# A change to a kernel

A Trainium2 kernel in raw Bass. Each change is traced through the code before it is run; then its result is given, and at the end why.

## The inputs

From the reference program:

~~~python
kernel_name = 'mk_conv_attn_hybrid_d2_conv_nchw512_r4_4c7895'
~~~

The reference program's inputs, by name, type and shape:

~~~text
x: float32 [4, 128, 16, 16]
L0_conv_wq: float32 [16, 128]
L0_conv_bq: float32 [16]
L0_conv_wk: float32 [16, 128]
L0_conv_bk: float32 [16]
L0_conv_wv: float32 [128, 128]
L0_conv_bv: float32 [128]
L0_conv_gamma: float32 [1]
L1_attn_Wk: float32 [128, 128]
L1_attn_Wq: float32 [128, 128]
L1_attn_Wv: float32 [128, 128]
L1_ffn_gate_w: float32 [8, 128]
L1_ffn_w1: float32 [8, 512, 128]
L1_ffn_b1: float32 [8, 512]
L1_ffn_w2: float32 [8, 128, 512]
L1_ffn_b2: float32 [8, 128]
~~~

## The kernel

This version passes the check below. Parts that the changes do not touch are left out, as marked.

~~~python
import numpy as np
import concourse.bass as bass
from concourse import mybir
from concourse.alu_op_type import AluOpType as ALU
from contextlib import ExitStack
B, C, H, W = 4, 128, 16, 16
TOK = H * W
T = B * TOK
HALF = T // 2
NHALF = T // HALF
C8 = C // 8
QK = 2 * C8
HEADS, DK = 8, 16
E, HID = 8, 512
MT = HID // 128
K2N = 2
K8 = W // K2N
WQ, W4 = 4, 4
TILES = HALF // 128
# ... lines 20 to 25 stand in the diff
    ACT = mybir.ActivationFunctionType
    AX = mybir.AxisListType
    comb_rows_dram = nc.dram_tensor("comb_rows", (NHALF, E, HALF), f32, kind="Internal").ap()
    with ExitStack() as ctx:
        def sb(name, shape, dt=f32):
            return ctx.enter_context(nc.sbuf_tensor(name, shape, dt))
        def sem(name):
            return ctx.enter_context(nc.semaphore(name))
        cst = sb("cst", [128, CONSTS])
        ident, avg, cen = cst[:, ID0:ID0 + 128], cst[:, AVG0:AVG0 + 128], cst[:, CEN0:CEN0 + 128]
        ones_par = cst[:, ONE0:ONE0 + 64].rearrange("p (g c) -> p g c", g=2)
        row16 = cst[:, ROW0:ROW0 + 1]
        index = cst[:, INDEX0:INDEX0 + E]
        convw_sb = sb("convw_sb", [128, QK + C])
        convb_sb = sb("convb_sb", [96 + C8, 1])
        bv_sb = sb("bv_sb", [128, C])
        gamma_sb = sb("gamma_sb", [128, 1])
        attw_sb = sb("attw_sb", [128, 5 * 128])
# ... lines 44 to 50 stand in the diff
        x_sb = sb("x_sb", [128, T])
        t1 = sb("t1", [128, T])
        t2 = x_sb
        xn = sb("xn", [128, T])
        dev = sb("dev", [128, T])
        sq = sb("sq", [128, T])
        table = sb("table", [1, 1])
        room = sb("room", [128, 8192])
        combB = room[:, 0:4096].rearrange("p (e t) -> p e t", e=E)
        G = room[:, 4096:4096 + GR * HALF].rearrange("p (g t) -> p g t", g=GR)
        part = room[:, 6144:7168].rearrange("p (s t) -> p s t", s=2)
        A = room[:, 0:2048].rearrange("p (k w v) -> p w k v", k=K8, w=W)
        S = room[:, 2048:4096].rearrange("p (q w k v) -> p q w k v", q=WQ, w=W4, k=K8)
# ... lines 64 to 66 left out
        nv, ny = (sb(n, [128, 2, TILES]) for n in ("nv", "ny"))
        half_power, euler = (sb(n, [128, TILES]) for n in ("half_power", "euler"))
        cmax = sb("cmax", [128, WQ, W4 * K8])
        csum = sb("csum", [128, WQ, W4, K8])
        crcp = sb("crcp", [128, WQ, W4, K8])
        g_top = sb("g_top", [128, TILES, 8])
        g_at = sb("g_at", [128, TILES, 8], mybir.dt.uint32)
        g_oh1 = sb("g_oh1", [128, TILES, E])
        g_oh2 = sb("g_oh2", [128, TILES, E])
        g_gap, g_exp, g_sum, g_rcp = (sb(n, [128, TILES]) for n in ("g_gap", "g_exp", "g_sum", "g_rcp"))
        comb = sb("comb", [128, NHALF, TILES, E])
        combT = room[0:E, 7168:8192]
# ... lines 79 to 97 stand in the diff
        convb_in, bv_in, czero, tzero = sem("convb_in"), sem("bv_in"), sem("czero"), sem("tzero")
        convw_in, attw_in, cst_in = sem("convw_in"), sem("attw_in"), sem("cst_in")
        w1_in, w2_in = [sem(f"w1_in{e}") for e in range(E)], [sem(f"w2_in{s}") for s in range(2)]
        w1h_ready, w1l_ready = sem("w1h_ready"), sem("w1l_ready")
        proj_done, cq_ready, ck_ready = sem("proj_done"), sem("cq_ready"), sem("ck_ready")
        vT_done, vT_ready, energy_done = sem("vT_done"), sem("vT_ready"), sem("energy_done")
        cmax_ready, shifted, exp_ready = sem("cmax_ready"), sem("shifted"), sem("exp_ready")
        csum_ready, crcp_ready, A_ready = sem("csum_ready"), sem("crcp_ready"), sem("A_ready")
        conv_done, t1_ready = sem("conv_done"), sem("t1_ready")
        table_loaded = sem("table_loaded")
        centered, dev_ready, sq_ready = sem("centered"), sem("dev_ready"), sem("sq_ready")
        var_done, spread_done, rstd_ready, xn_ready = sem("var_done"), sem("spread_done"), sem("rstd_ready"), sem("xn_ready")
        qkv_done, act_kq_ready, dve_kq_ready = sem("qkv_done"), sem("act_kq_ready"), sem("dve_kq_ready")
        v_done, v_ready, vzero = sem("v_done"), sem("v_ready"), sem("vzero")
        raw_done, max_ready = sem("raw_done"), sem("max_ready")
        nmT_done, nmT_ready = sem("nmT_done"), sem("nmT_ready")
        score_done, prob_ready, paired, pv_done = sem("score_done"), sem("prob_ready"), sem("paired"), sem("pv_done")
        sums_done = sem("sums_done")
        rcp_ready, att_ready, t2_ready = sem("rcp_ready"), sem("att_ready"), sem("t2_ready")
        logits_done, x2h_ready, x2l_ready = sem("logits_done"), sem("x2h_ready"), sem("x2l_ready")
        gstep, gap_ready, gexp_ready, comb_ready = sem("gstep"), sem("gap_ready"), sem("gexp_ready"), sem("comb_ready")
        onehot_ready, gsum_ready, grcp_ready = sem("onehot_ready"), sem("gsum_ready"), sem("grcp_ready")
# ... lines 120 to 126 stand in the diff
        def cols(p):
            return slice(p * HALF, (p + 1) * HALF)
        RAW_BANKS = [(4, 5), (6, 7)]
        SCORE_BANKS = [[(0, 1), (2, 3)], [(0, 1), (4, 5)], [(2, 3), (0, 1)], [(4, 5), (2, 3)]] + 4 * [[(4, 5), (6, 7)]]
        PV_BANK = [6, 0, 4, 4]
        SUM_BANK = [7, 1, 5, 5]
# ... lines 133 to 141 stand in the diff
        FIRST_KQ, SECOND_KQ = (6, 7, 4, 1), ((3, 0), (2, 0), (1, 0), (3, TOK))
        KQ_BANK = (4, 5, 6, 7)
        V_BANK = [1, 4]
        WARM_BANK = [3, 4, 0, 1]
# ... lines 146 to 162 stand in the diff
        def paired_by(u, s):
            return 2 * sum(PAIRED[:u]) + s + 1
        def raw_slot(n):
            r = n - RAW0
# ... lines 167 to 173 stand in the diff
        def _(sp):
            for p in range(NHALF):
                sp.dma_start(x_sb[:, cols(p)], x_in[:, cols(p)]).then_inc(x_in_s[p], 16)
            sp.dma_start(cst[:, :], consts).then_inc(cst_in, 16)
            sp.dma_start(attw_sb[:, :], attw).then_inc(attw_in, 16)
            for e in range(2):
                sp.dma_start(w1raw[e][:, :], w1[:, e * HID:(e + 1) * HID]).then_inc(w1_in[e], 16)
            sp.dma_start(gate_sb[:, :], gate).then_inc(cst_in, 16)
            sp.dma_start(b2_sb[:, :], b2).then_inc(cst_in, 16)
            sp.dma_start(b1_sb[:, :], b1).then_inc(cst_in, 16)
# ... lines 184 to 193 left out
            for e in range(2, E):
                sp.dma_start(w1raw[e][:, :], w1[:, e * HID:(e + 1) * HID]).then_inc(w1_in[e], 16)
            for n in range(2):
                half = slice(n * E // 2, (n + 1) * E // 2)
                sp.dma_start(w2_sb[:, half, :], w2[:, half, :]).then_inc(w2_in[n], 16)
            for p in range(NHALF):
                comb_everywhere(p, 0)
                comb_everywhere(p, 1)
            for p in range(NHALF):
                sp.wait_ge(acc_done, E * (p + 1))
                sp.dma_start(out[:, cols(p)], t2[:, cols(p)]).then_inc(out_sent, 16)
            sp.wait_ge(out_sent, 16 * NHALF)
        @block.gpsimd
        def _(pool):
# ... lines 208 to 215 stand in the diff
                nc.gpsimd.tensor_tensor(a, a, crcp[:, q].unsqueeze(3).broadcast_to([128, W4, K8, W]), ALU.mult)\
                    .then_inc(A_ready, 1)
            def low_weights(e):
                pool.wait_ge(w1h_ready, e + 1)
# ... lines 220 to 226 stand in the diff
                j = slice(2 * s, 2 * s + 2)
# ... lines 228 to 235 stand in the diff
                    pool.wait_ge(acc_done, k)
                nc.gpsimd.tensor_tensor(t2[:, cols(p)], t2[:, cols(p)], part[:, s, :], ALU.add).then_inc(acc_done, 1)
            def rstd(n):
                pool.wait_ge(nv_ready, n + 1)
                if n >= 2:
                    pool.wait_ge(spread_done, n - 1)
                k = len(norm_tiles(n))
                nc.gpsimd.tensor_tensor(ny[:, n % 2, 0:k], nv[:, n % 2, 0:k], half_power[:, 0:k], ALU.pow)\
                    .then_inc(rstd_ready, 1)
            def gate_exp(p):
# ... lines 246 to 258 left out
            rstd(4)
            for n in range(STEPS):
                for p in range(NHALF):
                    if n == GATING[p] + G_EXP:
                        gate_exp(p)
                if n == NORM + 2:
                    rstd(5)
                if n in SCORES:
                    for s in range(2):
# ... lines 268 to 276 stand in the diff
            act.dma_start(convw_sb[:, :], convw).then_inc(convw_in, 16)
            act.dma_start(convb_sb[:, :], convb).then_inc(convb_in, 16)
            act.dma_start(bv_sb[:, :], bv.partition_broadcast(128)).then_inc(bv_in, 16)
            act.dma_start(gamma_sb[:, :], gamma.partition_broadcast(128)).then_inc(bv_in, 16)
            act.wait_ge(tzero, 1)
            nc.scalar.activation(table[0:1, 0:1], table[0:1, 0:1], ACT.Exp).then_inc(table_loaded, 1)
            act.wait_ge(convb_in, 16)
            act.wait_ge(czero, 1)
            for p in range(NHALF):
# ... lines 286 to 289 left out
                nc.scalar.activation(ck[32:32 + C8, pair, :], PS[32:32 + C8, p, 0:TOK].rearrange("c (b n) -> c b n", b=2),
# ... lines 291 to 296 left out
            def norm_square(n):
                c = NORM_COLS[n]
                act.wait_ge(centered, n + 1)
                nc.scalar.activation(sq[:, c], PS[:, CEN_BANK[n], 0:c.stop - c.start], ACT.Square).then_inc(sq_ready, 1)
            def norm_dev(n):
                c = NORM_COLS[n]
                nc.scalar.activation(dev[:, c], PS[:, CEN_BANK[n], 0:c.stop - c.start], ACT.Copy).then_inc(dev_ready, 1)
            def high_weights(e):
                act.wait_ge(w1_in[e], 16)
# ... lines 306 to 317 stand in the diff
                    nc.scalar.activation(kT[g][:, c], src, ACT.Copy).then_inc(act_kq_ready, 1)
                else:
                    nc.scalar.activation(qT[g][:, c], src, ACT.Identity, bias=row16).then_inc(act_kq_ready, 1)
            def first_heads(n):
                act.wait_ge(qkv_done, n + 1)
                heads_out(n, PS[:, FIRST_KQ[n], 0:TOK], NORM_COLS[0])
            def second_heads(n):
                act.wait_ge(qkv_done, 4 + n + 1)
                bank, c = SECOND_KQ[n]
                heads_out(n, PS[:, bank, c:c + TOK], NORM_COLS[1])
            def other_heads(n):
                act.wait_ge(qkv_done, 8 + n + 1)
# ... lines 330 to 337 stand in the diff
                    nc.scalar.activation(dst[:, :, 48 * par:48 * par + DK], src[:, :, DK * par:DK * (par + 1)], ACT.Copy)\
                        .then_inc(v_ready, 1)
            def exps(u, s):
# ... lines 341 to 356 stand in the diff
            conv_exp(1)
            high_weights(0)
            high_weights(1)
            for q in range(2, WQ):
                conv_exp(q)
            for e in range(2, E):
                high_weights(e)
            for n in range(2):
                norm_square(n)
# ... lines 366 to 382 left out
            other_heads(0)
            load_table(ACT.Gelu)
            other_heads(1)
            for n in range(STEPS):
                if n in SCORES:
                    for s in range(2):
                        exps(SCORES[n], s)
                gelu(n)
                for h in HEADS_AT.get(n, ()):
# ... lines 392 to 398 stand in the diff
                if n == NORM:
                    norm_square(5)
                    norm_dev(5)
        @block.vector
        def _(dve):
            nc.vector.memset(table[0:1, 0:1], 0.0).then_inc(tzero, 1)
            dve.wait_ge(convb_in, 16)
            dve.wait_ge(czero, 1)
            for p in range(NHALF):
# ... lines 408 to 411 left out
                nc.vector.tensor_scalar(ck[0:C8, pair, :], PS[0:C8, p, 0:TOK].rearrange("c (b n) -> c b n", b=2),
# ... lines 413 to 418 left out
            def shift(q):
# ... lines 420 to 423 left out
                nc.vector.tensor_tensor(S[:, q].rearrange("p w k v -> p (w k) v"), e,
                                        cmax[:, q].unsqueeze(2).broadcast_to([128, W4 * K8, W]),
                                        ALU.subtract).then_inc(shifted, 1)
# ... lines 427 to 444 left out
            def conv_add(n):
                c, b = NORM_COLS[n], NORM_COLS[n].start // TOK
                k = (c.stop - c.start) // TOK
# ... lines 448 to 450 left out
                nc.vector.scalar_tensor_tensor(
                    t1[:, c].rearrange("p (b n) -> p b n", b=k), PS[:, 4 + b:4 + b + k, 0:TOK],
# ... lines 453 to 470 left out
                nc.vector.tensor_tensor(xn[:, c], dev[:, c], PS[:, VAR_BANK[n], 0:c.stop - c.start],
                                        ALU.mult).then_inc(xn_ready, 1)
            def heads_out(n):
                g = n // 2
                dve.wait_ge(qkv_done, n + 1)
                src, c = PS[:, FIRST_KQ[n], 0:TOK], NORM_COLS[0]
                if n % 2 == 0:
                    nc.vector.tensor_copy(kT[g][:, c], src).then_inc(dve_kq_ready, 1)
                else:
# ... lines 480 to 492 stand in the diff
                for g in range(2):
                    dve.wait_ge(nmT_done, 2 * b + g + 1)
                    nc.vector.tensor_tensor(kT[g][:, tok], kT[g][:, tok], PS[:, NMT_BANK[b][g], 0:TOK], ALU.add)\
                        .then_inc(nmT_ready, 1)
            def max_rows():
                for g in range(2):
                    dve.wait_ge(nmT_done, 4 + g + 1)
                    nc.vector.tensor_tensor(kT[g][:, cols(1)], kT[g][:, cols(1)], PS[:, 4 + g, :], ALU.add)\
                        .then_inc(nmT_ready, 1)
            def attend(b):
                tok = slice(b * TOK, (b + 1) * TOK)
                dve.wait_ge(sums_done, 2 * (b + 1))
                nc.vector.reciprocal(att[:, b % 2, :], PS[:, SUM_BANK[b], 0:TOK]).then_inc(rcp_ready, 1)
                dve.wait_ge(rcp_ready, b + 1)
                dve.wait_ge(pv_done, 2 * (b + 1))
                nc.vector.tensor_tensor(att[:, b % 2, :], PS[:, PV_BANK[b], 0:TOK], att[:, b % 2, :], ALU.mult)\
# ... lines 509 to 515 left out
            def low_x2(n):
                c = NORM_COLS[n]
                dve.wait_ge(x2h_ready, n - 2)
                nc.vector.tensor_tensor(x2l[:, c], xn[:, c], x2h[:, c].bitcast(f32), ALU.subtract)\
                    .then_inc(x2l_ready, 1)
            def spread(v):
                return v.unsqueeze(2).broadcast_to([128, TILES, E])
            def top_logits(p):
                dve.wait_ge(logits_done, p + 1)
                for t in range(TILES):
                    last = nc.vector.max(g_top[:, t, :], PS[:, GATE_BANK[p], t * E:(t + 1) * E])
                then(last)
            def top_experts(p):
                for t in range(TILES):
                    last = nc.vector.max_index(g_at[:, t, :], g_top[:, t, :], PS[:, GATE_BANK[p], t * E:(t + 1) * E])
                then(last)
                nc.vector.tensor_tensor(g_gap[:, :], g_top[:, :, 1], g_top[:, :, 0], ALU.subtract)\
                    .then_inc(gap_ready, 1)
                for k, onehot in enumerate((g_oh1, g_oh2)):
                    nc.vector.tensor_tensor(onehot[:, :, :], index.unsqueeze(1).broadcast_to([128, TILES, E]),
                                            spread(g_at[:, :, k]), ALU.is_equal).then_inc(onehot_ready, 1)
            def top_weights(p):
                dve.wait_ge(gexp_ready, p + 1)
                dve.wait_ge(onehot_ready, 2 * (p + 1))
                nc.vector.tensor_scalar(g_sum[:, :], g_exp[:, :], 1.0, None, ALU.add).then_inc(gsum_ready, 1)
                then(nc.vector.tensor_tensor(g_oh2[:, :, :], g_oh2[:, :, :], spread(g_exp[:, :]), ALU.mult))
                dve.wait_ge(gsum_ready, p + 1)
                nc.vector.reciprocal(g_rcp[:, :], g_sum[:, :]).then_inc(grcp_ready, 1)
                then(nc.vector.tensor_tensor(g_oh1[:, :, :], g_oh1[:, :, :], g_oh2[:, :, :], ALU.add))
                dve.wait_ge(grcp_ready, p + 1)
                nc.vector.tensor_tensor(comb[:, p], g_oh1[:, :, :], spread(g_rcp[:, :]), ALU.mult)\
                    .then_inc(comb_ready, 1)
# ... lines 548 to 557 stand in the diff
                if k >= 2:
                    dve.wait_ge(acc_done, k - 1)
                nc.vector.scalar_tensor_tensor(part[:, k % 2, :], PS[:, Y_BANK[k % 2], :], b2_sb[:, k % E:k % E + 1],
                                               combB[:, k % E, :], ALU.add, ALU.mult).then_inc(part_ready, 1)
            for n in range(3):
                conv_add(n)
            norm_variance(0)
            norm_variance(1)
            norm_out(0)
            norm_out(1)
            for n in range(2, 4):
                heads_out(n)
            dve.wait_ge(vzero, 2)
# ... lines 571 to 591 left out
            for n in range(STEPS):
                if raw_slot(n):
                    raw_max(*raw_slot(n))
                if n == RAW0 + RAW_STEPS:
                    max_rows()
                if n in ATTENDS:
                    attend(ATTENDS[n])
                if n == NORM + 2:
                    norm_variance(5)
                if n == NORM + 3:
                    norm_out(5)
                    high_x2(5)
                    low_x2(5)
# ... lines 605 to 611 stand in the diff
                    if g == G_LOGITS:
                        top_logits(p)
                    if g == G_ORDER:
                        top_experts(p)
                    if g == G_WEIGHTS:
                        top_weights(p)
                    if g == G_ROWS:
                        comb_rows(p)
            weigh(VISITS - 1)
            dve.wait_ge(part_ready, VISITS)
            dve.wait_ge(acc_done, VISITS - 1)
            nc.vector.tensor_tensor(t2[:, cols(1)], t2[:, cols(1)], part[:, (VISITS - 1) % 2, :], ALU.add).then_inc(acc_done, 1)
        @block.tensor
        def _(pe):
            mm = nc.tensor.matmul
            pe.wait_ge(convw_in, 16)
            for p in range(NHALF):
                pe.wait_ge(x_in_s[p], 16)
                x2 = x_sb[:, cols(p)].rearrange("c (b g n) -> c g b n", b=2, g=K2N)
                for g in range(K2N):
                    mm(PS[64 + 32 * g:64 + 32 * g + C8, p, :].rearrange("c (b w h) -> c b w h", b=2, w=W),
                       convw_sb[:, 0:C8], x_sb[:, cols(p)].rearrange("c (b h w) -> c b w h", b=2, h=H),
                       start=True, stop=True)
                for g in range(K2N):
                    last = mm(PS[32 * g:32 * g + C8, p, 0:TOK].rearrange("c (b n) -> c b n", b=2), convw_sb[:, C8:QK],
                              x2[:, g], start=True, stop=True)
                last.then_inc(proj_done, 1)
            def energy(q):
                if q == 0:
                    pe.wait_ge(cq_ready, 2 * NHALF)
                    pe.wait_ge(ck_ready, 2 * NHALF)
                for w in range(W4):
                    for b in range(B):
                        last = mm(PS[32 * b:32 * (b + 1), q, w * K8 * W:(w + 1) * K8 * W],
                                  cq[:, b, W4 * q + w, :, :].rearrange("c h k -> c (h k)"), ck[:, b, :],
                                  start=True, stop=True)
                last.then_inc(energy_done, 1)
            x_k = x_sb[:, :].rearrange("c (n k) -> c k n", k=K8)
            def conv_values(i):
                for k in range(4 * i, 4 * i + 4):
                    last = mm(PS[:, 4 + i, (k % 4) * C:(k % 4 + 1) * C], x_k[:, k, :], convw_sb[:, QK:QK + C],
                              start=True, stop=True)
                last.then_inc(vT_done, 1)
            def conv_apply(g):
# ... lines 656 to 658 left out
                for k in range(K8):
                    for b in range(B):
                        rows = slice(32 * b, 32 * (b + 1))
                        last = mm(PS[:, 4 + b, g * 128:(g + 1) * 128], vT[rows, k, :],
                                  A[rows, 8 * g:8 * (g + 1), k, :], start=(k == 0), stop=(k == K8 - 1))
                        if g and k == K8 - 1:
                            last.then_inc(conv_done, 1)
            def norm_center(n):
# ... lines 667 to 671 left out
                mm(PS[:, CEN_BANK[n], 0:c.stop - c.start], cen, (t1 if n < 3 else t2)[:, c], start=True, stop=True)\
                    .then_inc(centered, 1)
            def norm_var(n):
                pe.wait_ge(sq_ready, n + 1)
                for j, t in enumerate(norm_tiles(n)):
                    last = mm(PS[:, VAR_BANK[n], j:j + 1], sq[:, t * 128:(t + 1) * 128], avg[:, 0:1],
                              start=True, stop=True)
                last.then_inc(var_done, 1)
            def norm_spread(n):
                pe.wait_ge(rstd_ready, n + 1)
                for j in range(len(norm_tiles(n))):
                    last = nc.tensor.transpose(PS[:, VAR_BANK[n], j * 128:(j + 1) * 128],
                                               ny[:, n % 2, j:j + 1].broadcast_to([128, 128]), ident)
                last.then_inc(spread_done, 1)
            def project_first(n):
# ... lines 687 to 692 left out
                mm(PS[:, FIRST_KQ[n], 0:TOK], attw_sb[:, w * 128:(w + 1) * 128], xn[:, 0:TOK], start=True, stop=True)\
                    .then_inc(qkv_done, 1)
            def project_second(n):
# ... lines 696 to 703 left out
                mm(PS[:, bank, c:c + TOK], attw_sb[:, w * 128:(w + 1) * 128], xn[:, TOK:HALF], start=True, stop=True)\
                    .then_inc(qkv_done, 1)
            def project_other(n):
                w = 2 * (n % 2) + n // 2
                mm(PS[:, KQ_BANK[n], :], attw_sb[:, w * 128:(w + 1) * 128], xn[:, cols(1)], start=True, stop=True)\
                    .then_inc(qkv_done, 1)
            def project_half(n, i):
                w, c = 2 * (n % 2) + n // 2, HALF + i * TOK
                last = mm(PS[:, KQ_BANK[n], i * TOK:(i + 1) * TOK], attw_sb[:, w * 128:(w + 1) * 128],
                          xn[:, c:c + TOK], start=True, stop=True)
                if i:
                    last.then_inc(qkv_done, 1)
            def warm(stage, count, n=HID):
                pe.wait_ge(w1h_ready, 1)
                for _ in range(count):
                    mm(PS[:, WARM_BANK[stage], 0:n], w1h[0][:, 0:128], w1h[0][:, 0:n], start=True, stop=True)
            def project_v(p):
                pe.wait_ge(act_kq_ready, 7 if p else 5)
                for t in range(TILES):
                    last = mm(PS[:, V_BANK[p], t * 128:(t + 1) * 128],
                              xn[:, p * HALF + t * 128:p * HALF + (t + 1) * 128],
                              attw_sb[:, 512:640], start=True, stop=True)
                last.then_inc(v_done, 1)
            def head_rows(j):
                return slice(32 * j, 32 * j + 32)
            def raw_scores(t, s):
# ... lines 730 to 737 left out
                for g in range(2):
                    for a, bank in enumerate(RAW_BANKS[s]):
                        rows = head_rows(2 * s + a)
                        last = mm(PS[:, bank, g * TOK:(g + 1) * TOK], kT[g][rows, t * 128:(t + 1) * 128],
                                  qT[g][rows, b * TOK:(b + 1) * TOK], start=True, stop=True)
                last.then_inc(raw_done, 1)
            def raw_heads(t, g):
                if t == TILES and g == 0:
                    pe.wait_ge(act_kq_ready, 10)
                    pe.wait_ge(v_ready, 2 * NHALF)
                else:
                    pe.wait_ge(max_ready, 2 * t + g)
                b = t // 2
                for j in range(4):
                    last = mm(PS[:, 4 + j, 0:TOK], kT[g][head_rows(j), t * 128:(t + 1) * 128],
                              qT[g][head_rows(j), b * TOK:(b + 1) * TOK], start=True, stop=True)
                last.then_inc(raw_done, 1)
            def image_max_transpose(b):
                pe.wait_ge(max_ready, 4 * (b + 1))
                if b:
                    pe.wait_ge(prob_ready, 2)
# ... lines 759 to 771 stand in the diff
                if u == 0:
                    pe.wait_ge(v_ready, 2)
                    pe.wait_ge(xn_ready, 3)
                pe.wait_ge(nmT_ready, 2 * (b + 1))
                if u == 1 and s == 0:
                    pe.wait_ge(prob_ready, 1)
                if u == 1 and s == 1:
                    pe.wait_ge(max_ready, 4 * 2 - 1)
                if u == 2 and s == 0:
                    pe.wait_ge(prob_ready, 3)
                if u == 3 and s == 0:
                    pe.wait_ge(prob_ready, 5)
                tok = slice(b * TOK, (b + 1) * TOK)
                for mt in range(2):
                    m = slice(b * TOK + mt * 128, b * TOK + (mt + 1) * 128)
                    for a, bank in enumerate(SCORE_BANKS[u][s]):
                        rows = head_rows(2 * s + a)
                        last = mm(PS[:, bank, mt * TOK:(mt + 1) * TOK], qT[g][rows, m], kT[g][rows, tok],
                                  start=True, stop=True)
                last.then_inc(score_done, 1)
            def scores_of_four(u):
                b, g = u // 2, u % 2
                pe.wait_ge(nmT_ready, 6)
                pe.wait_ge(prob_ready, 2 * u)
                if u == 6:
                    pe.wait_ge(t2_ready, 3)
                tok = slice(b * TOK, (b + 1) * TOK)
                for mt in range(2):
                    m = slice(b * TOK + mt * 128, b * TOK + (mt + 1) * 128)
                    for j in range(4):
                        last = mm(PS[:, 4 + j, mt * TOK:(mt + 1) * TOK], qT[g][head_rows(j), m],
                                  kT[g][head_rows(j), tok], start=True, stop=True)
                        if mt and j % 2:
                            last.then_inc(score_done, 1)
            def values(u):
                b, g = u // 2, u % 2
                pe.wait_ge(prob_ready, 2 * u + 2)
                if u == 0:
                    pe.wait_ge(max_ready, 4 * 2)
                if g == 0 and b >= 2:
# ... lines 812 to 819 stand in the diff
                b, g = u // 2, u % 2
                pe.wait_ge(prob_ready, 2 * u + 2)
                if PAIRED[u]:
                    pe.wait_ge(paired, paired_by(u, 1))
                if g == 0 and b >= 2:
# ... lines 825 to 831 stand in the diff
            def logits(p):
                pe.wait_ge(xn_ready, 5 + p)
                for t in range(TILES):
                    last = mm(PS[:, GATE_BANK[p], t * E:(t + 1) * E], xn[:, p * HALF + t * 128:p * HALF + (t + 1) * 128],
                              gate_sb[:, :], start=True, stop=True)
                last.then_inc(logits_done, 1)
            def comb_rows(p):
                pe.wait_ge(comb_ready, p + 1)
                for t in range(TILES):
                    last = nc.tensor.transpose(PS[0:E, GATE_BANK[p], t * 128:(t + 1) * 128], comb[:, p, t, :], ident)
                last.then_inc(combT_done, 1)
            def up(n):
                e, p, m = n // MT % E, n // (MT * E), n % MT
                if m == 0 and p == 0:
                    pe.wait_ge(w1l_ready, e + 1)
                if n >= 2:
                    pe.wait_ge(gelu_done, n - 1)
                if n % (MT * E) == 0:
                    pe.wait_ge(x2h_ready, p + 2)
                o, ms = PS[:, U_BANK[n % 2], :], slice(m * 128, (m + 1) * 128)
                mm(o, w1h[e][:, ms], x2h[:, cols(p)], start=True, stop=False)
                mm(o, w1l[e][:, ms], x2h[:, cols(p)], start=False, stop=False)
                if n % (MT * E) == 0:
                    pe.wait_ge(x2l_ready, p + 2)
                mm(o, w1h[e][:, ms], x2l[:, cols(p)], start=False, stop=True).then_inc(up_done, 1)
            def down(n):
                k, m = n // MT, n % MT
                e = k % E
                if m == 0:
                    if k in (0, E // 2):
                        pe.wait_ge(w2_in[k // (E // 2)], 16)
                    if k >= 2:
                        pe.wait_ge(part_ready, k - 1)
                    if k == 1:
                        pe.wait_ge(combT_ready, 1)
                y, ms = PS[:, Y_BANK[k % 2], :], slice(m * 128, (m + 1) * 128)
                if n < SPLIT0:
                    pe.wait_ge(gelu_done, n + 1)
# ... lines 870 to 880 stand in the diff
            for i in range(2):
                conv_values(i)
            for g in range(2):
                conv_apply(g)
            pe.wait_ge(cst_in, 64)
            warm(0, 2)
            norm_center(0)
            norm_center(1)
            norm_var(0)
# ... lines 890 to 942 left out
            for n in range(STEPS):
# ... lines 944 to 947 left out
                if n in SCORES:
                    scores_of_four(SCORES[n])
# ... lines 950 to 954 left out
                for p in range(NHALF):
# ... lines 956 to 964 left out
                if n in ATTENDS:
                    for u in (2 * ATTENDS[n], 2 * ATTENDS[n] + 1):
# ... lines 967 to 972 left out
            for n in range(STEPS - LAGS[-1], STEPS):
                down(n)
def kernel(**inputs):
# ... lines 976 to 978 left out
    def by_parity(w):
        w = w.reshape(C, HEADS // 2, 2, DK).transpose(0, 2, 1, 3)
        return np.pad(w, ((0, 0), (0, 0), (0, 0), (0, 32 - DK))).reshape(C, 256)
# ... lines 982 to 984 left out
    consts[:, ONE0:ONE0 + DK] = 1.0
    consts[:, ONE0 + 32 + DK:ONE0 + 64] = 1.0
    consts[:, CEN0:CEN0 + 128] = np.eye(128) - 1.0 / C
    consts[:, ROW0] = np.arange(128) % 32 == DK
    consts[:, INDEX0:INDEX0 + E] = np.arange(E)
    arrays = {
        "x": a["x"].reshape(B, C, TOK).transpose(1, 0, 2).reshape(C, T),
        "convw": np.concatenate([a["L0_conv_wq"].T, a["L0_conv_wk"].T, a["L0_conv_wv"].T], axis=1),
# ... lines 993 to 997 left out
        "gate": a["L1_ffn_gate_w"].T,
        "w1": a["L1_ffn_w1"].transpose(2, 0, 1).reshape(C, E * HID),
        "w2": a["L1_ffn_w2"].reshape(E, C, MT, 128).transpose(3, 0, 2, 1).reshape(128, E, HID),
        "b1": a["L1_ffn_b1"].reshape(E, MT, 128).transpose(2, 0, 1).reshape(128, E * MT),
        "b2": a["L1_ffn_b2"].T,
# ... lines 1003 to 1006 left out
    args = [nc.dram_tensor(k, v.shape, mybir.dt.from_np(v.dtype), kind="ExternalInput").ap()
            for k, v in arrays.items()]
    out = nc.dram_tensor("out", (C, T), mybir.dt.float32, kind="ExternalOutput").ap()
# ... lines 1010 to 1012 left out
~~~

## The check

Each version is built for the chip and then run in the instruction-level simulator with its race detector on. The run must end, and the outputs must be finite and agree with the reference within bounds. A version can fail by a data race, a semaphore race, a deadlock, NaN or inf, wrong values, a read of memory that it has not written, or a refusal by the build. The simulator fills memory that was never written with NaN and refuses most reads of bytes that still belong to an earlier tile.

## Change 1, to the kernel above

~~~diff
--- before.py
+++ after.py
@@ -20,6 +20,7 @@
 EPS = 1e-5
 GR, HR = 4, 4
 BIG = 1e38
+W2_ORDER = [3, 4, 5, 6, 7, 0, 1, 2]
 ID0, AVG0, CEN0, ONE0, ROW0, INDEX0, CONSTS = 0, 128, 256, 384, 448, 449, 457
 def hybrid_program(nc, x_in, convw, convb, bv, gamma, attw, gate, w1, w2, b1, b2, consts, out):
     f32, f32r = mybir.dt.float32, mybir.dt.float32r
@@ -44,7 +45,9 @@
         gate_sb = sb("gate_sb", [128, E])
         b2_sb = sb("b2_sb", [128, E])
         b1_sb = sb("b1_sb", [128, E * MT])
-        w1raw = [sb(f"w1raw{e}", [128, HID]) for e in range(E)]
+        with ExitStack() as early:
+            w1raw = [early.enter_context(nc.sbuf_tensor(f"w1raw{e}", [128, HID], f32)) for e in range(E)]
+        w2h = [sb(f"w2h{e}", [128, HID], f32r) for e in range(E)]
         w1h = [sb(f"w1h{e}", [128, HID], f32r) for e in range(E)]
         w1l = [sb(f"w1l{e}", [128, HID], f32r) for e in range(E)]
         w2_sb = sb("w2_sb", [128, E, HID])
@@ -79,19 +82,22 @@
         x2h = sb("x2h", [128, T], f32r)
         x2l = sb("x2l", [128, T], f32r)
         att = sb("att", [128, 2, TOK])
+        kT = [sb(f"kT{g}", [128, T]) for g in range(2)]
+        qT = [sb(f"qT{g}", [128, T]) for g in range(2)]
+        other_nmx = sb("other_nmx", [128, 2, TILES, 128])
+        other_vpad = sb("other_vpad", [128, TILES, HEADS, 32])
+        shared_probs = sb("shared_probs", [128, 2, 4, 2, TOK])
         with ExitStack() as early:
-            def attention(name, shape):
-                return early.enter_context(nc.sbuf_tensor(name, shape, f32))
-            kT = [attention(f"kT{g}", [128, T]) for g in range(2)]
-            qT = [attention(f"qT{g}", [128, T]) for g in range(2)]
-            nmx = attention("nmx", [128, 2, T // 128, 128])
-            pairs = attention("pairs", [128, 2, 4, TOK])
-            probs = attention("probs", [128, 4, 4, 2, TOK])
-            vpad = attention("vpad", [128, T // 128, HEADS, 32])
-        w2l = [sb(f"w2l{e}", [128, HID], f32r) for e in range(E)]
-        w2h = [sb(f"w2h{e}", [128, HID], f32r) for e in range(E)]
+            pairs = early.enter_context(nc.sbuf_tensor("pairs", [128, 2, 4, TOK], f32))
+        w2l = {e: sb(f"w2l{e}", [128, HID], f32r) for e in W2_ORDER[4:]}
+        with ExitStack() as early:
+            first_probs = early.enter_context(nc.sbuf_tensor("first_probs", [128, 2, 4, 2, TOK], f32))
+            first_nmx = early.enter_context(nc.sbuf_tensor("first_nmx", [128, 2, TILES, 128], f32))
+            first_vpad = early.enter_context(nc.sbuf_tensor("first_vpad", [128, TILES, HEADS, 32], f32))
         Gh = sb("Gh", [128, GR, HALF], f32r)
         Gl = sb("Gl", [128, GR, HALF], f32r)
+        w2l.update({e: sb(f"w2l{e}", [128, HID], f32r) for e in W2_ORDER[:4]})
+        nmx, vpad = (first_nmx, other_nmx), (first_vpad, other_vpad)
         PS = ctx.enter_context(nc.psum_tensor("PS", [128, 8, 512], f32))
         x_in_s = [sem(f"x_in{p}") for p in range(NHALF)]
         nv_ready, powers = sem("nv_ready"), sem("powers")
@@ -120,7 +126,8 @@
         combT_done, combT_ready, comb_out = sem("combT_done"), sem("combT_ready"), sem("comb_out")
         combB_in = [sem(f"combB_in{e}") for e in range(E)]
         w2h_ready, w2l_ready = sem("w2h_ready"), sem("w2l_ready")
-        g_high, g_low = sem("g_high"), sem("g_low")
+        g_high = {name: sem(f"g_high_{name}") for name in ("act", "dve")}
+        g_low = {name: sem(f"g_low_{name}") for name in ("dve", "pool")}
         up_done, gelu_done, down_done = sem("up_done"), sem("gelu_done"), sem("down_done")
         part_ready, acc_done, out_sent = sem("part_ready"), sem("acc_done"), sem("out_sent")
         block = ctx.enter_context(nc.Block())
@@ -133,9 +140,9 @@
         PAIRED = [True, True, False, False, True, True, True, True]
         NMT_BANK = [(3, 2), (2, 3)]
         VISITS = NHALF * E
-        LAGS = [1] * 9 + [2] + [3] * (MT * VISITS - 10)
+        LAGS = [1] * 9 + [2, 3, 4, 2, 3, 4] + [5, 2, 3, 4] * 2 + [5, 2] + [3] * (MT * VISITS - 25)
         STEPS = MT * VISITS
-        WEIGH_LAG = 8
+        WEIGH_LAG = 9
         NORM_COLS = 2 * [slice(0, TOK), slice(TOK, HALF), slice(HALF, T)]
         CEN_BANK = [0, 1, 2, 2, 3, 4]
         VAR_BANK = [3, 5, 0, 6, 7, 5]
@@ -146,17 +153,25 @@
         U_BANK, Y_BANK, GATE_BANK = (0, 1), (2, 3), (3, 4)
         GATING = [0, 32]
         RAW0, RAW_STEPS, NORM = 2, 8, 27
-        SCORES, ATTENDS = {11: 4, 14: 5, 19: 6, 22: 7}, {16: 2, 24: 3}
+        SCORES, ATTENDS = {11: 4, 15: 5, 19: 6, 23: 7}, {16: 2, 24: 3}
         HEADS_AT = {0: (2, 3)}
         VALUES_AT = 1
         G_LOGITS, G_ORDER, G_EXP, G_WEIGHTS, G_ROWS = 0, 1, 2, 2, 4
-        SPLIT0 = MT * E
-        HIGH_W2 = {26: 0, 27: 1, 29: 2, 30: 3, 31: 4, 33: 5, 34: 6, 35: 7}
-        LOW_W2 = {27: 0, 28: 1, 30: 2, 31: 3, 37: 4, 39: 5, 41: 6, 43: 7}
+        SPLIT0, SECOND = 3 * MT, MT * E
+        HIGH_W2 = {n: e for n, e in enumerate(W2_ORDER)}
+        LOW_W2 = {**{n + 1: e for n, e in enumerate(W2_ORDER[:4])}, 26: 7, 27: 0, 29: 1, 31: 2}
+        def high_engine(n):
+            return "dve" if n < SECOND else "act"
+        def low_engine(n):
+            return "pool" if n < SECOND and n % 2 else "dve"
+        def high_count(n):
+            return sum(high_engine(k) == high_engine(n) for k in range(SPLIT0, n + 1))
+        def low_count(n):
+            return sum(low_engine(k) == low_engine(n) for k in range(SPLIT0, n + 1))
         def downs(n):
-            lag = [LAGS[k] - (k - 1 in SCORES) for k in (n - 1, n) if k >= 0]
-            done = [max(0, k + 1 - l) for k, l in zip((n - 1, n)[-len(lag):], lag)]
-            return range(done[0] if n else 0, done[-1])
+            return range(max(0, n - LAGS[n - 1]) if n else 0, n + 1 - LAGS[n])
+        def probs_of(u):
+            return (first_probs if u < 2 else shared_probs)[:, u % 2]
         def norm_tiles(n):
             cols = NORM_COLS[n]
             return range(cols.start // 128, cols.stop // 128)
@@ -167,7 +182,7 @@
             return (TILES + r // 2, r % 2) if 0 <= r < RAW_STEPS else None
         def weigh_visit(n):
             for k in range(VISITS):
-                if n == MT * k + WEIGH_LAG + (k == E) - (k > E):
+                if n == MT * k + WEIGH_LAG - 2 * (k > E):
                     return k
             return None
         @block.sync
@@ -208,8 +223,9 @@
             nc.gpsimd.memset(room[0:32 + C8, 5120:7680], 0.0).then_inc(czero, 1)
             nc.gpsimd.memset(half_power[:, :], -0.5)
             nc.gpsimd.memset(euler[:, :], float(np.exp(1.0))).then_inc(powers, 1)
-            nc.gpsimd.memset(vpad[:, :, :, :], 0.0).then_inc(vzero, 1)
-            nc.gpsimd.memset(nmx[:, :, :, :], 0.0).then_inc(vzero, 1)
+            for p in range(NHALF):
+                nc.gpsimd.memset(vpad[p][:, :, :, :], 0.0).then_inc(vzero, 1)
+                nc.gpsimd.memset(nmx[p][:, :, :, :], 0.0).then_inc(vzero, 1)
             for q in range(WQ):
                 pool.wait_ge(crcp_ready, q + 1)
                 a = A[:, q * W4:(q + 1) * W4, :, :]
@@ -220,7 +236,12 @@
                 nc.gpsimd.tensor_tensor(w1l[e][:, :], w1raw[e][:, :], w1h[e][:, :].bitcast(f32), ALU.subtract)\
                     .then_inc(w1l_ready, 1)
             def low_weights2(e):
-                pool.wait_ge(w2h_ready, e + 1)
+                pool.wait_ge(w2h_ready, W2_ORDER.index(e) + 1)
+                if e == W2_ORDER[0]:
+                    pool.wait_ge(pv_done, 4)
+                    pool.wait_ge(sums_done, 4)
+                if e == W2_ORDER[4]:
+                    pool.wait_ge(sums_done, 8)
                 nc.gpsimd.tensor_tensor(w2l[e][:, :], w2_sb[:, e, :], w2h[e][:, :].bitcast(f32), ALU.subtract)\
                     .then_inc(w2l_ready, 1)
             def pair(u, s):
@@ -228,8 +249,12 @@
                 pool.wait_ge(prob_ready, 2 * u + s + 1)
                 if u >= 2:
                     pool.wait_ge(sums_done, u - 1)
-                nc.gpsimd.tensor_tensor(pairs[:, u % 2, j, :], probs[:, u % 4, j, 0, :], probs[:, u % 4, j, 1, :],
+                nc.gpsimd.tensor_tensor(pairs[:, u % 2, j, :], probs_of(u)[:, j, 0, :], probs_of(u)[:, j, 1, :],
                                         ALU.add).then_inc(paired, 1)
+            def low_gelu(n):
+                pool.wait_ge(g_high["dve"], high_count(n))
+                nc.gpsimd.tensor_tensor(Gl[:, n % GR, :], G[:, n % GR, :], Gh[:, n % GR, :].bitcast(f32), ALU.subtract)\
+                    .then_inc(g_low["pool"], 1)
             def accumulate(k, s, p):
                 pool.wait_ge(part_ready, k + 1)
                 if not (isinstance(k, int) and k == 0):
@@ -268,9 +293,11 @@
                         pair(SCORES[n], s)
                 if n in LOW_W2:
                     low_weights2(LOW_W2[n])
-                if n >= WEIGH_LAG and n % MT == 0:
-                    k = (n - WEIGH_LAG) // MT
-                    accumulate(k, k % 2, k // E)
+                for k in range(VISITS - 2):
+                    if n == MT * k + WEIGH_LAG - (k >= E):
+                        accumulate(k, k % 2, k // E)
+                if n >= SPLIT0 and low_engine(n) == "pool":
+                    low_gelu(n)
             accumulate(VISITS - 2, 0, 1)
         @block.scalar
         def _(act):
@@ -306,12 +333,13 @@
                 nc.scalar.activation(w1h[e][:, :], w1raw[e][:, :], ACT.Copy).then_inc(w1h_ready, 1)
             def high_weights2(e):
                 act.wait_ge(w2_in[e // (E // 2)], 16)
-                if e == 0:
-                    act.wait_ge(pv_done, 8)
+                act.wait_ge(w1l_ready, e + 1)
                 nc.scalar.activation(w2h[e][:, :], w2_sb[:, e, :], ACT.Copy).then_inc(w2h_ready, 1)
             def high_gelu(n):
                 act.wait_ge(gelu_done, n + 1)
-                nc.scalar.activation(Gh[:, n % GR, :], G[:, n % GR, :], ACT.Copy).then_inc(g_high, 1)
+                act.wait_ge(down_done, n - GR + 1)
+                nc.scalar.activation(Gh[:, n % GR, :], G[:, n % GR, :], ACT.Copy)\
+                    .then_inc(g_high["act"], 1)
             def heads_out(n, src, c):
                 g = n // 2
                 if n % 2 == 0:
@@ -330,8 +358,8 @@
                 heads_out(n, PS[:, KQ_BANK[n], :], cols(1))
             def values_out(p):
                 act.wait_ge(v_done, p + 1)
-                act.wait_ge(vzero, 2)
-                dst = vpad[:, TILES * p:TILES * (p + 1), :, :].rearrange("p t h c -> p (t h c)")\
+                act.wait_ge(vzero, 2 * (p + 1))
+                dst = vpad[p][:, :, :, :].rearrange("p t h c -> p (t h c)")\
                     .rearrange("p (th r) -> p th r", r=64)
                 src = PS[:, V_BANK[p], :].rearrange("p (th r) -> p th r", r=32)
                 for par in range(2):
@@ -341,16 +369,19 @@
                 banks = SCORE_BANKS[u][s]
                 act.wait_ge(score_done, 2 * u + s + 1)
                 if u >= 4:
-                    act.wait_ge(pv_done, u - 3)
-                    act.wait_ge(sums_done, u - 3)
-                nc.scalar.activation(probs[:, u % 4, 2 * s:2 * s + 2, :, :].rearrange("p a b c -> p (a b c)"),
+                    act.wait_ge(pv_done, u - 1)
+                    act.wait_ge(sums_done, u - 1)
+                nc.scalar.activation(probs_of(u)[:, 2 * s:2 * s + 2, :, :].rearrange("p a b c -> p (a b c)"),
                                      PS[:, banks[0]:banks[-1] + 1, :].rearrange("p a b -> p (a b)"), ACT.Exp,
                                      scale=DK ** -0.5).then_inc(prob_ready, 1)
             def gelu(n):
                 c = MT * (n // MT % E) + n % MT
                 act.wait_ge(up_done, n + 1)
-                if n >= GR:
-                    act.wait_ge(down_done, n - GR + 1)
+                k = n - GR
+                if 0 <= k < SPLIT0:
+                    act.wait_ge(down_done, k + 1)
+                if k >= SPLIT0:
+                    act.wait_ge(g_low[low_engine(k)], low_count(k))
                 nc.scalar.activation(G[:, n % GR, :], PS[:, U_BANK[n % 2], :], ACT.Gelu, bias=b1_sb[:, c:c + 1])\
                     .then_inc(gelu_done, 1)
             conv_exp(0)
@@ -392,7 +423,7 @@
                     other_heads(h)
                 if n == VALUES_AT:
                     values_out(1)
-                if n >= SPLIT0:
+                if n >= SECOND:
                     high_gelu(n)
                 if n in HIGH_W2:
                     high_weights2(HIGH_W2[n])
@@ -480,13 +511,15 @@
                     nc.vector.tensor_scalar(qT[g][:, c], src, row16, None, ALU.add).then_inc(dve_kq_ready, 1)
             def raw_max(t, s):
                 dve.wait_ge(raw_done, 2 * t + s + 1)
+                if t == TILES:
+                    dve.wait_ge(vzero, 4)
                 if t < TILES:
                     banks = RAW_BANKS[s]
                     src = PS[:, banks[0]:banks[1] + 1, :].rearrange("p b (g m) -> p b g m", g=2)
-                    dst = nmx[:, :, t, :].rearrange("p g (j c) -> p j g c", c=32)[:, 2 * s:2 * s + 2, :, DK]
+                    dst = nmx[0][:, :, t, :].rearrange("p g (j c) -> p j g c", c=32)[:, 2 * s:2 * s + 2, :, DK]
                 else:
                     src = PS[:, 4:8, 0:TOK]
-                    dst = nmx[:, s, t, :].rearrange("p (j c) -> p j c", c=32)[:, :, DK]
+                    dst = nmx[1][:, s, t - TILES, :].rearrange("p (j c) -> p j c", c=32)[:, :, DK]
                 nc.vector.tensor_reduce(dst, src, AX.X, ALU.max, negate=True).then_inc(max_ready, 1)
             def image_max_rows(b):
                 tok = slice(b * TOK, (b + 1) * TOK)
@@ -548,10 +581,18 @@
             def comb_rows(p):
                 dve.wait_ge(combT_done, p + 1)
                 nc.vector.tensor_copy(combT[:, cols(p)], PS[0:E, GATE_BANK[p], :]).then_inc(combT_ready, 1)
+            def high_gelu(n):
+                dve.wait_ge(gelu_done, n + 1)
+                if n == SPLIT0:
+                    dve.wait_ge(pv_done, 4)
+                    dve.wait_ge(sums_done, 4)
+                if n >= SPLIT0 + GR:
+                    dve.wait_ge(down_done, n - GR + 1)
+                nc.vector.tensor_copy(Gh[:, n % GR, :], G[:, n % GR, :]).then_inc(g_high["dve"], 1)
             def low_gelu(n):
-                dve.wait_ge(g_high, n - SPLIT0 + 1)
+                dve.wait_ge(g_high[high_engine(n)], high_count(n))
                 nc.vector.tensor_tensor(Gl[:, n % GR, :], G[:, n % GR, :], Gh[:, n % GR, :].bitcast(f32), ALU.subtract)\
-                    .then_inc(g_low, 1)
+                    .then_inc(g_low["dve"], 1)
             def weigh(k):
                 dve.wait_ge(down_done, MT * (k + 1))
                 dve.wait_ge(combB_in[k % E], 16 * (k // E + 1))
@@ -605,7 +646,9 @@
                 k = weigh_visit(n)
                 if k is not None:
                     weigh(k)
-                if n >= SPLIT0:
+                if SPLIT0 <= n < SECOND:
+                    high_gelu(n)
+                if n >= SPLIT0 and low_engine(n) == "dve":
                     low_gelu(n)
                 for p in range(NHALF):
                     g = n - GATING[p]
@@ -759,13 +802,13 @@
                 for g in range(2):
                     for t in range(2):
                         last = nc.tensor.transpose(PS[:, NMT_BANK[b][g], t * 128:(t + 1) * 128],
-                                                   nmx[:, g, 2 * b + t, :], ident)
+                                                   nmx[0][:, g, 2 * b + t, :], ident)
                     last.then_inc(nmT_done, 1)
             def max_transpose():
                 pe.wait_ge(max_ready, 4 * TILES)
                 for g in range(2):
                     for t in range(TILES):
-                        last = nc.tensor.transpose(PS[:, 4 + g, t * 128:(t + 1) * 128], nmx[:, g, TILES + t, :], ident)
+                        last = nc.tensor.transpose(PS[:, 4 + g, t * 128:(t + 1) * 128], nmx[1][:, g, t, :], ident)
                     last.then_inc(nmT_done, 1)
             def scores(u, s):
                 b, g = u // 2, u % 2
@@ -812,8 +855,8 @@
                     pe.wait_ge(t2_ready, b)
                 for mt in range(2):
                     for j in range(4):
-                        last = mm(PS[head_rows(j), PV_BANK[b], 0:TOK], vpad[:, 2 * b + mt, 2 * j + g, :],
-                                  probs[:, u % 4, j, mt, :], start=(g == 0 and mt == 0), stop=(g == 1 and mt == 1),
+                        last = mm(PS[head_rows(j), PV_BANK[b], 0:TOK], vpad[b // 2][:, 2 * (b % 2) + mt, 2 * j + g, :],
+                                  probs_of(u)[:, j, mt, :], start=(g == 0 and mt == 0), stop=(g == 1 and mt == 1),
                                   skip_group_check=True)
                 last.then_inc(pv_done, 1)
             def sums(u):
@@ -825,7 +868,7 @@
                     pe.wait_ge(t2_ready, b)
                 for mt in range(1 if PAIRED[u] else 2):
                     for j in range(4):
-                        addend = pairs[:, u % 2, j, :] if PAIRED[u] else probs[:, u % 4, j, mt, :]
+                        addend = pairs[:, u % 2, j, :] if PAIRED[u] else probs_of(u)[:, j, mt, :]
                         last = mm(PS[head_rows(j), SUM_BANK[b], 0:TOK], ones_par[:, g, :], addend,
                                   start=(g == 0 and mt == 0), stop=(g == 1), skip_group_check=True)
                 last.then_inc(sums_done, 1)
@@ -870,11 +913,11 @@
                     mm(y, w2_sb[:, e, ms], G[:, n % GR, :], start=(m == 0), stop=(m == MT - 1)).then_inc(down_done, 1)
                     return
                 if m == 0:
-                    pe.wait_ge(w2l_ready, e + 1)
-                pe.wait_ge(g_high, n - SPLIT0 + 1)
+                    pe.wait_ge(w2l_ready, W2_ORDER.index(e) + 1)
+                pe.wait_ge(g_high[high_engine(n)], high_count(n))
                 mm(y, w2h[e][:, ms], Gh[:, n % GR, :], start=(m == 0), stop=False)
                 mm(y, w2l[e][:, ms], Gh[:, n % GR, :], start=False, stop=False)
-                pe.wait_ge(g_low, n - SPLIT0 + 1)
+                pe.wait_ge(g_low[low_engine(n)], low_count(n))
                 mm(y, w2h[e][:, ms], Gl[:, n % GR, :], start=False, stop=(m == MT - 1)).then_inc(down_done, 1)
             for q in range(WQ):
                 energy(q)
~~~

### Trace

1. The hunks in order.
- `W2_ORDER = [3,4,5,6,7,0,1,2]`.
- `w1raw` moves into an early scope, and `w2h` is allocated after it.
- `kT`, `qT`, `other_nmx`, `other_vpad` and `shared_probs` become permanent. `pairs` is released before `w2l[7,0,1,2]`. `first_probs`, `first_nmx` and `first_vpad` are released before `Gh`, `Gl` and `w2l[3..6]`.
- `g_high` and `g_low` get one semaphore per engine.
- `LAGS` is new, `WEIGH_LAG` is 9.
- `SCORES` moves 14→15 and 22→23 (banks 4–7). `SPLIT0` = 12, `SECOND` = 32. New `HIGH_W2`, `LOW_W2`, `downs`, `probs_of`.
- `weigh_visit` steps change.
- Pool: four memsets on `vzero`, new waits in `low_weights2`, new `low_gelu`, new `accumulate` steps.
- ACT: waits change in `high_weights2`, `high_gelu`, `values_out`, `exps`, `gelu`.
- DVE: `raw_max` indices, new `high_gelu`, `low_gelu` counts.
- PE: `nmx`, `vpad` and probs indices, and the waits in `down`.

2. Space, in KiB per partition. Before: `w1raw` 16, plus the attention scope 16+8+8+32+8 = 72, which covers its 48 of successors: 88. After: 16 (`w1raw`/`w2h`), 16+4+4+16 permanent, 8 (`pairs`), 16+4+4 (first half): 88. There is no growth.

3. Reused bytes, taking allocation order as address order.
- `w2h[e]` lies on `w1raw[e]`. `act.wait_ge(w1l_ready, e + 1)` follows Pool's read, and Pool had waited on `w1h_ready` for ACT's read.
- `w2l[7,0,1,2]` (8192 B) lie on `pairs` (8192 B). `pool.wait_ge(sums_done, 8)` stands before e = 7, the first of the four on Pool (steps 26, 27, 29, 31).
- `Gh` and `Gl` (16384 B) lie on `first_probs`, used for u = 0, 1. `high_gelu(12)` waits for `pv_done` 4 and `sums_done` 4, and every `low_gelu` waits on `g_high`.
- `w2l[3..6]` lie on `first_nmx` and `first_vpad`. `pv_done` 4 follows `values(3)`, the last reader of `vpad[0]`. The `nmx[0]` transposes feed `nmT_ready`, which `scores` waits on earlier.

4. First writes. `vzero` counts `vpad[0]`, `nmx[0]`, `vpad[1]`, `nmx[1]`. `values_out(p)` waits for 2 and 4, DVE for 2, and `raw_max(4, s)` for 4. `shared_probs` slot u%2 is written by `exps(2)` and `exps(3)`. `exps(4)` waits for `pv_done` and `sums_done` 3, the readers of u = 2. `exps(6)` waits for 5, and `sums(4)` waited on `paired`, so Pool's read is covered too.

5. Operands. Pool's `low_gelu` touches SBUF only, all three operands start at partition 0, and each has 4-byte elements. DVE's copy `G`→`Gh` is SBUF to SBUF. The Trainium skill does not say anything against a float32r destination for an engine write.

6. The `G` ring. `gelu(15)` waits for `down_done` 12, which is `down(11)`, the last direct reader. `gelu(16)` waits for `g_low["dve"]` 1, which follows both reads of slot 0. `gelu(17)` waits for `g_low["pool"]` 1 (n = 13). `Gh` and `Gl` are rewritten after `down_done` n−3 in both versions of `high_gelu`. Each semaphore has a single incrementing engine, and `low_count(32)` = 10 even steps (12..30) + 1 = 11 on DVE.

7. `downs`. `LAGS` has 9+6+8+2 = 25 entries before the threes. Steps 1–8 issue 0–7, step 12 issues 8–10, step 16 issues 11–14, step 20 issues 15–18, step 24 issues 19–22, step 26 issues 23, step 63 issues 60, and the tail issues 61–63. Each is issued once.

8. Is there a wait cycle? `up(n)` is placed in left-out lines; step n is assumed.
- `up(16)` needs `gelu(14)`, which needs `down(10)` from step 12.
- `down(12)` needs `part_ready` 2 (`weigh(1)`, DVE step 13, `down_done` 8) and `w2l_ready` 1 (Pool step 1).
- `down(17)` needs Pool step 17, behind `accumulate(2)`, which needs `weigh(2)` and `down_done` 12 from step 16.
- `down(20)` at step 24 needs `weigh(3)` at step 21, which needs `down(15)` from step 20.
- `down(28)` at step 31 needs `w2l_ready` 5: Pool step 26, after `sums(7)` at step 24.
- `down(40)` at step 43 needs `weigh(8)` at step 41. `weigh(14)` falls on step 63, and `weigh(15)` (67) is left to the tail. Pool accumulates k = 0..13 in the loop and 14 after it.
- Pool step 1 needs `pv_done` 4. `ATTENDS` holds only images 2 and 3, so `values(2)` and `values(3)` are issued in left-out lines.
No cycle appears in these chains.

9. The moved scores. `scores_of_four(5)` now runs at step 15 and writes `PS[:, 4 + j, ...]`. On ACT, step 15 runs `exps(5, 0)` before `gelu(15)`. It reads banks 4–5 and raises `prob_ready` to 11. At step 16, `ATTENDS` gives u = 4, then 5. `values(4)` writes `PS[head_rows(j), PV_BANK[2] = 4, 0:TOK]` with `start=True`, and `sums(4)` writes `SUM_BANK[2] = 5`. Does anything hold these writes behind `exps(5, 0)`?

10. The waits that PE has passed by then.
- `values(4)`: `pe.wait_ge(prob_ready, 2 * u + 2)` = 10, met by `exps(4, 1)` at step 11. `t2_ready` 2 comes from image 1.
- `sums(4)`: `prob_ready` 10, and `paired_by(4, 1)` = 2·2+2 = 6, met at Pool step 11.
- `up(16)`: `gelu_done` 15, which is `gelu(14)`, ahead of `exps(5, 0)` in ACT's stream.
- `down(11..14)`: `gelu_done` 12, `w2l_ready` 1, `g_high["dve"]` up to 3 (after `gelu(14)`), `g_low` of 12, 13 and 14, `part_ready` 2. All of these stem from ACT work of step 14 or earlier.

In the passing version the exps ran at step 14 ahead of `gelu(14)`. The Trainium skill, PSUM — Partial Sum Buffer, states that ScalarE's queue is strict FIFO, so `up(16)`'s wait covered them. With the move to step 15 that cover is gone. The TensorE write to bank 4 and the ScalarE read of bank 4, on the same bytes, have no semaphore between them. The same page states that two engines on one bank and quadrant collide and that readers get wrong data.

11. The second pair has the same shape. `exps(7, 0)` at step 23 reads banks 4–5 and brings `prob_ready` to 15. `values(6)` at step 24 waits for 14 and `t2_ready` 3. `up(24)` waits for `gelu(22)`, and `down(22)` reaches back no further than that. The body of the `ATTENDS` loop on PE (lines 967–972) is left out and is not touched by the diff.

12. Weighing. Space, reused bytes, first writes and semaphore counts close, and no deadlock chain was found. The missing order between `exps(5, 0)` and `values(4)` on bank 4 is a property of the printed waits, so it holds on every schedule. It is met at step 16, before the repeat at step 24 and before any output is compared. The run is expected to stop there on a PSUM data race. The remaining doubt is a wait inside the left-out lines of PE's loop.

Verdict before the run: it fails with a data race (chance of passing: 17 in 100).

### Result

The version failed with a data race.

~~~text
PsumBankConflict: PSUM bank conflict (core 0): PE WRITE(PS) and the earlier Activation READ(PS) both use PSUM bank 5, partitions 0-31, and nothing orders them: the earlier instruction is Activation instruction #80 and engine PE is only synchronized with Activation instructions through #79.
Prior Instruction I-450 : ACT Activation wait:S[sums_done]>=4 out=[dt.float32@shared_probs_set+2048:[[4096, 128], [1, 1024]]] in=[dt.float32@PS_set+2048:[[4096, 128], [1, 1024]], 0, 0.25, 0] func=ActivationFunctionType.Exp  update:S[prob_ready]++1
Current Instruction I-1770 :  PE Matmult wait:S[t2_ready]>=2 out=[dt.float32@PS_set+2560:[[4096, 32], [1, 256]]] in=[dt.float32@pairs_set:[[2048, 128], [1, 256]], dt.float32@cst_set+384:[[457, 128], [1, 32]]] start_tensor_calc=True stop_tensor_calc=False tile_size=(128, 32) tile_position=(0, 0) 
~~~

## Trying a fix

Steps 9 to 11 found it. Activation #80, with `sums_done` 4 and `shared_probs` offset 2048, is `exps(5, 0)` reading banks 4 and 5; PE, synchronized through #79, writes bank 5 in `sums(4)`. The moved `SCORES` step removed the order. `values(4)`, `sums(4)`, `values(6)` and `sums(6)` need `prob_ready` 11 and 15.

~~~diff
--- before.py
+++ after.py
@@ -849,5 +849,5 @@
             def values(u):
                 b, g = u // 2, u % 2
-                pe.wait_ge(prob_ready, 2 * u + 2)
+                pe.wait_ge(prob_ready, 2 * u + 2 + (g == 0 and b >= 2))
                 if u == 0:
                     pe.wait_ge(max_ready, 4 * 2)
@@ -862,5 +862,5 @@
             def sums(u):
                 b, g = u // 2, u % 2
-                pe.wait_ge(prob_ready, 2 * u + 2)
+                pe.wait_ge(prob_ready, 2 * u + 2 + (g == 0 and b >= 2))
                 if PAIRED[u]:
                     pe.wait_ge(paired, paired_by(u, 1))
~~~

Counts 11 and 15 are raised by `exps(5, 0)` and `exps(7, 0)`, so both bank reads end before PE overwrites banks 4 and 5. Those exps stand before `gelu(15)` and `gelu(23)` on ACT, and their scores are issued on PE one step before the values, so no wait cycle appears. Storage is unchanged. The remaining risk is a fault that the early stop hid, among the reused bytes, the split engines or the left-out lines; it weighs moderately. Chance of passing: 77 in 100.

The patched version passed the check.

The pass confirms that `prob_ready` 11 supplies the order that the message found missing. That 15 was needed rests on step 11's reading, part of which is in left-out lines, since no run met that pair without it. The patched version was not run on a chip. The patch cures the fault. PE gives up the overlap of these writes, and of whatever stands behind them in its stream, with `exps(5, 0)` and `exps(7, 0)`. Within each image, the wait of whichever of `values` and `sums` stands later on PE is spare; no run tested the two hunks, or the two counts, alone.

## Why change 1 failed

The rule comes from the message and from the Trainium skill, PSUM — Partial Sum Buffer: a TensorE write and a ScalarE read of one bank and quadrant must be ordered by semaphores, directly or through a chain of waits. Before the change, `pe.wait_ge(gelu_done, n - 1)` in `up(16)` likely gave that order by accident; its place on PE is left out. On a chip the same order is missing, and whether the two meet depends on timing (not run).

The trace in hindsight. Steps 9 and 10 decided it: no wait on PE reaches `prob_ready` 11 before `sums(4)` writes at step 16. Step 12 names `values(4)` on bank 4 as the place where the run would stop; it stopped at `sums(4)` on bank 5. The order of the two is in left-out lines, and the run does not show whether the write to bank 4 was unordered as well. Step 3 guessed address order and step 8 assumed where `up(n)` stands; the patched version passes the simulator with the lines they concern unchanged. Step 5 accepted the float32r destination on a supposed silence of the skill, which is no ground; a better one is `low_x2`, in which DVE already writes the float32r `x2l` in the passing kernel. The result settles step 12's doubt: no hidden wait orders `sums(4)` after `exps(5, 0)`. Step 11's repeat was not reached in the failing run, and the patched version holds both `values(6)` and `sums(6)` back until `prob_ready` 15.

To carry over. When a change moves a ScalarE read of PSUM to a later step, list every later access by another engine to each bank and quadrant it reads, and find the semaphore count, direct or through a chain, that holds each one back. A cover that came from an unrelated wait such as `gelu_done` is lost once the read falls behind that instruction.
